# A change to a kernel

A Trainium2 kernel in Tile for eight cores. Each change is traced through the code before it is run; then its result is given, and at the end why.

## The reference

~~~python
import numpy as np
import jax
import jax.numpy as jnp
def _softmax(x, axis=-1):
    return jax.nn.softmax(x, axis=axis)
def _gelu(x):
    return jax.nn.gelu(x, approximate=True)
def _silu(x):
    return jax.nn.silu(x)
def _sigmoid(x):
    return jax.nn.sigmoid(x)
def _layernorm(x, axis=-1, eps=1e-05):
    m = jnp.mean(x, axis=axis, keepdims=True)
    v = jnp.var(x, axis=axis, keepdims=True)
    return (x - m) / jnp.sqrt(v + eps)
def _scatter_add(tgt, idx, src, axis=0):
    return tgt.at[idx].add(src)
def _segment_sum(src, seg, n):
    return jax.ops.segment_sum(src, seg, n)
kernel_name = 'mk_seq_postln_d1_jaxref_r8_fe6ef7'
def setup_float32(seed: int=0):
    np.random.seed(seed)
    _w = jnp.asarray
    def _L0_attn_setup():
        import jax, jax.numpy as jnp
        import numpy as np
        D = 128
        H = 16
        DH = D // H
        key = jax.random.key(0)
        ks = jax.random.split(key, 7)
        s = 0.02
        return {'z': jax.random.normal(ks[0], (8, 128, D), dtype=jnp.float32), 'ln_w': jnp.ones((D,), dtype=jnp.float32), 'ln_b': jnp.zeros((D,), dtype=jnp.float32), 'W_qkv': jax.random.normal(ks[1], (D, 3 * D), dtype=jnp.float32) * s, 'b_qkv': jnp.zeros((3 * D,), dtype=jnp.float32), 'W_proj': jax.random.normal(ks[2], (D, D), dtype=jnp.float32) * s, 'b_proj': jnp.zeros((D,), dtype=jnp.float32)}
    _L0_attn_in = _L0_attn_setup()
    def _L0_ffn_setup():
        import jax, jax.numpy as jnp
        import numpy as np
        D = 128
        N_EXP = 8
        TOP_K = 1
        key = jax.random.key(0)
        ks = jax.random.split(key, 7)
        s = 0.02
        return {'x': jax.random.normal(ks[0], (4, 256, D), jnp.float32), 'gate_w': jax.random.normal(ks[1], (D, N_EXP), jnp.float32) * s, 'gate_b': jnp.zeros((N_EXP,), jnp.float32), 'w1': jax.random.normal(ks[2], (N_EXP, D, 4 * D), jnp.float32) * s, 'b1': jnp.zeros((N_EXP, 4 * D), jnp.float32), 'w2': jax.random.normal(ks[3], (N_EXP, 4 * D, D), jnp.float32) * s, 'b2': jnp.zeros((N_EXP, D), jnp.float32)}
    _L0_ffn_in = _L0_ffn_setup()
    _d = {'L0_attn_z': _L0_attn_in['z'], 'L0_attn_ln_w': _L0_attn_in['ln_w'], 'L0_attn_ln_b': _L0_attn_in['ln_b'], 'L0_attn_W_qkv': _L0_attn_in['W_qkv'], 'L0_attn_b_qkv': _L0_attn_in['b_qkv'], 'L0_attn_W_proj': _L0_attn_in['W_proj'], 'L0_attn_b_proj': _L0_attn_in['b_proj'], 'L0_ffn_gate_w': _L0_ffn_in['gate_w'], 'L0_ffn_gate_b': _L0_ffn_in['gate_b'], 'L0_ffn_w1': _L0_ffn_in['w1'], 'L0_ffn_b1': _L0_ffn_in['b1'], 'L0_ffn_w2': _L0_ffn_in['w2'], 'L0_ffn_b2': _L0_ffn_in['b2']}
    _x0 = _d['L0_attn_z']
    _d['L0_attn_z'] = jax.random.normal(jax.random.fold_in(jax.random.key(0), 1), (8, 512, 128), dtype=_x0.dtype)
    del _x0
    return _d
def reference_float32(L0_attn_z, L0_attn_ln_w, L0_attn_ln_b, L0_attn_W_qkv, L0_attn_b_qkv, L0_attn_W_proj, L0_attn_b_proj, L0_ffn_gate_w, L0_ffn_gate_b, L0_ffn_w1, L0_ffn_b1, L0_ffn_w2, L0_ffn_b2):
    def _L0_attn_ref(z, ln_w, ln_b, W_qkv, b_qkv, W_proj, b_proj):
        import jax, jax.numpy as jnp
        import numpy as np
        D = 128
        H = 16
        DH = D // H
        b, n, d = z.shape
        mu = jnp.mean(z, axis=-1, keepdims=True)
        var = jnp.var(z, axis=-1, keepdims=True)
        zn = (z - mu) / jnp.sqrt(var + 1e-05) * ln_w + ln_b
        qkv = (zn @ W_qkv + b_qkv).reshape(b, n, 3, H, DH)
        q = qkv[:, :, 0].transpose(0, 2, 1, 3)
        k = qkv[:, :, 1].transpose(0, 2, 1, 3)
        v = qkv[:, :, 2].transpose(0, 2, 1, 3)
        scale = 1.0 / jnp.sqrt(jnp.asarray(DH, dtype=z.dtype))
        scores = jnp.einsum('bhqd,bhkd->bhqk', q, k) * scale
        attn = jax.nn.softmax(scores, axis=-1)
        msa = jnp.einsum('bhqk,bhkd->bhqd', attn, v)
        msa_cat = msa.transpose(0, 2, 1, 3).reshape(b, n, d)
        out = msa_cat @ W_proj + b_proj
        return z + out
    def _L0_ffn_ref(x, gate_w, gate_b, w1, b1, w2, b2):
        import jax, jax.numpy as jnp
        import numpy as np
        D = 128
        N_EXP = 8
        TOP_K = 1
        b, s, d = x.shape
        xf = x.reshape(-1, d)
        logits = xf @ gate_w + gate_b
        pb = jax.nn.softmax(logits, axis=-1)
        _, idx = jax.lax.top_k(pb, TOP_K)
        sel = jnp.any(idx[:, :, None] == jnp.arange(N_EXP)[None, None, :], axis=1)
        weights = pb * sel
        def expert_step(acc, params):
            w1e, b1e, w2e, b2e, wgt = params
            h = jax.nn.gelu(xf @ w1e + b1e, approximate=False)
            y = h @ w2e + b2e
            return (acc + wgt[:, None] * y, None)
        out0 = jnp.zeros_like(xf)
        out, _ = jax.lax.scan(expert_step, out0, (w1, b1, w2, b2, weights.T))
        return out.reshape(b, s, d)
    x = L0_attn_z
    x = _layernorm(x + _L0_attn_ref(x, L0_attn_ln_w, L0_attn_ln_b, L0_attn_W_qkv, L0_attn_b_qkv, L0_attn_W_proj, L0_attn_b_proj), axis=-1)
    x = _layernorm(x + _L0_ffn_ref(x, L0_ffn_gate_w, L0_ffn_gate_b, L0_ffn_w1, L0_ffn_b1, L0_ffn_w2, L0_ffn_b2), axis=-1)
    return x
_drawn_inputs = setup_float32
def setup_float32(seed=0):
    import zlib
    import numpy as np
    out = dict(_drawn_inputs(seed))
    spreads = {'L0_attn_ln_w': (1.0, 0.6),
     'L0_attn_ln_b': (0.0, 0.8),
     'L0_attn_b_qkv': (0.0, 0.665),
     'L0_attn_b_proj': (0.0, 0.1),
     'L0_ffn_gate_b': (0.0, 0.5),
     'L0_ffn_b1': (0.0, 0.8),
     'L0_ffn_b2': (0.0, 0.474)}
    factors = {'L0_attn_W_qkv': 8.0,
     'L0_attn_W_proj': 4.265,
     'L0_ffn_gate_w': 3.063,
     'L0_ffn_w1': 5.991,
     'L0_ffn_w2': 5.461}
    for name, (base, spread) in spreads.items():
        noise = np.random.default_rng([zlib.crc32(name.encode()), seed]).standard_normal(out[name].shape)
        drawn = base * np.exp(spread * noise) if base else spread * noise
        out[name] = jnp.asarray(drawn.astype(out[name].dtype))
    for name, factor in factors.items():
        out[name] = (out[name] * factor).astype(out[name].dtype)
    return out
def setup_inputs():
    return {k: jnp.asarray(v).astype(jnp.bfloat16) for k, v in setup_float32(0).items()}
def reference(**inputs):
    out = reference_float32(**{k: v.astype(jnp.float32) for k, v in inputs.items()})
    return jax.tree.map(lambda v: v.astype(jnp.bfloat16), out)
~~~

## The kernel

This version passes the check below.

~~~python
import numpy as np
from concourse import bass
from concourse import mybir
from concourse.masks import make_identity
dt = mybir.dt
AF = mybir.ActivationFunctionType
ALU = mybir.AluOpType
AX = mybir.AxisListType
ALPHA = 0.45
SUM_LO, SUM_HI = 1e-19, 1e19
SCALE = 8 ** -0.5
NWARM = 12
NWARM2 = 4
def input_shard_spec():
    return {"L0_attn_z": (("core_a", "core_b", "hbm"), None, None)}
def kernel(tc, ins, outs):
    nc = tc.nc
    f32, f32r, bf16 = dt.float32, dt.float32r, dt.bfloat16
    z = ins["L0_attn_z"]
    out = outs[0]
    with (
        tc.sbuf_pool(name="c", bufs=1) as cp,
        tc.sbuf_pool(name="w", bufs=2) as wp,
        tc.sbuf_pool(name="pp", bufs=8) as pp,
        tc.psum_pool(name="psS", bufs=2) as psS,
        tc.psum_pool(name="psA", bufs=2) as psA,
        tc.psum_pool(name="psM", bufs=2) as psM,
    ):
        def stile(name, shape=(128, 2, 512), dtype=f32):
            return psS.tile(list(shape), dtype, name=name, tag="s")
        def mtile(name, shape=(128, 512), dtype=f32):
            return psM.tile(list(shape), dtype, name=name, tag="m")
        def atile(name):
            return psA.tile([128, 512], f32, name=name, tag="a")
        with tc.manual_schedule():
            body(tc, nc, ins, out, z, cp, wp, pp, stile, mtile, atile)
def body(tc, nc, ins, out, z, cp, wp, pp, stile, mtile_, atile):
    alt = []
    def mtile(name, shape=(128, 512), dtype=dt.float32):
        return (alt[0] if alt else mtile_)(name, shape, dtype)
    f32, f32r, bf16 = dt.float32, dt.float32r, dt.bfloat16
    g_ = nc.gpsimd
    v_ = nc.vector
    a_ = nc.scalar
    pe = nc.tensor
    zt = cp.tile([128, 4, 128], bf16, name="zt")
    zr = z[0].rearrange("(p b) d -> p b d", b=4)
    nc.sync.dma_start(out=zt[:, 0:2], in_=zr[:, 0:2])
    a_.dma_start(out=zt[:, 2:4], in_=zr[:, 2:4])
    wqkv = cp.tile([128, 384], bf16, name="wqkv")
    a_.dma_start(out=wqkv[:], in_=ins["L0_attn_W_qkv"][:, :])
    a_.preload_act_table_set("natural_log_exp_and_others")
    lnc = cp.tile([128, 2], bf16, name="lnc")
    nc.sync.dma_start(out=lnc[:, 0:1], in_=ins["L0_attn_ln_w"][:].rearrange("(p o) -> p o", o=1))
    nc.sync.dma_start(out=lnc[:, 1:2], in_=ins["L0_attn_ln_b"][:].rearrange("(p o) -> p o", o=1))
    rows = cp.tile([1, 512], bf16, name="rows")
    nc.sync.dma_start(out=rows[:, 0:384], in_=ins["L0_attn_b_qkv"][:].rearrange("(o n) -> o n", o=1))
    mk = np.zeros((128, 16), np.float32)
    p = np.arange(128)
    r = (p % 32) // 8
    mk[:, 0] = (r == 1)
    mk[:, 1] = np.where(r == 3, 0.0, -3.0e38)
    mk[:, 2] = (r != 3)
    mk[:, 3] = (r == 2)
    mk[:, 4] = (r == 3)
    mk[:, 5:13] = np.arange(8, 0, -1)
    mk[:, 13] = np.where(r == 3, ALPHA, -ALPHA)
    mk[:, 14] = np.where(r == 3, -ALPHA, 0.0)
    mk[:, 15] = np.where(r == 3, 0.0, 1 - ALPHA)
    mkd = nc.inline_tensor(mk, name="mk")
    mks = cp.tile([128, 16], f32, name="mks")
    nc.sync.dma_start(out=mks[:], in_=mkd[:, :])
    negw = mks[:, 5:13]
    nc.sync.dma_start(out=rows[:, 384:512], in_=ins["L0_attn_b_proj"][:].rearrange("(o n) -> o n", o=1))
    grow = cp.tile([1, 8], bf16, name="grow")
    nc.sync.dma_start(out=grow[:], in_=ins["L0_ffn_gate_b"][:].rearrange("(o n) -> o n", o=1))
    wpj = cp.tile([128, 128], bf16, name="wpj")
    nc.sync.dma_start(out=wpj[:], in_=ins["L0_attn_W_proj"][:, :])
    gw = cp.tile([128, 8], bf16, name="gw")
    nc.sync.dma_start(out=gw[:], in_=ins["L0_ffn_gate_w"][:, :])
    b1 = cp.tile([8, 512], bf16, name="b1")
    nc.sync.dma_start(out=b1[:], in_=ins["L0_ffn_b1"][:, :])
    b2 = cp.tile([8, 128], bf16, name="b2")
    nc.sync.dma_start(out=b2[:], in_=ins["L0_ffn_b2"][:, :])
    w1 = cp.tile([128, 8, 512], bf16, name="w1")
    nc.sync.dma_start(out=w1[:], in_=ins["L0_ffn_w1"][:, :, :].rearrange("e d f -> d e f"))
    w2 = cp.tile([128, 8, 4, 128], bf16, name="w2")
    nc.sync.dma_start(out=w2[:], in_=ins["L0_ffn_w2"][:, :, :].rearrange("e (c p) d -> p e c d", p=128))
    wu = cp.tile([128, 512], bf16, name="wu")
    v_.memset(wu[:], 0.0)
    eps_t = cp.tile([128, 1], f32, name="eps_t")
    v_.memset(eps_t[:], 1e-5)
    ones_b = cp.tile([1, 128], bf16, name="ones_b")
    v_.memset(ones_b[:], 1.0)
    ones_r = cp.tile([128, 2], f32r, name="ones_r")
    v_.memset(ones_r[:].bitcast(f32), 1.0)
    idf = cp.tile([128, 128], f32, name="idf")
    make_identity(nc, idf[:])
    wps = atile("wps")
    def warm(n):
        for _ in range(4 * n):
            pe.matmul(wps[:, 0:128], lhsT=wu[:, 0:128], rhs=wu[:, 0:128], start=True, stop=True)
    warm(NWARM)
    bq = cp.tile([1, 16, 4, 8], bf16, name="bq")
    bk = cp.tile([1, 16, 4, 8], bf16, name="bk")
    wq = cp.tile([128, 16, 4, 8], bf16, name="wq")
    wk = cp.tile([128, 16, 4, 8], bf16, name="wk")
    def spread(eng, dst, src, P):
        eng.tensor_copy(
            dst[:], src.rearrange("p (h d) -> p h d", d=8).unsqueeze(2).broadcast_to([P, 16, 4, 8]))
    vpad = cp.tile([128, 8, 8, 136], f32r, name="vpad")
    def vpad_init(b):
        c = 64 if b % 2 == 0 else 0
        g_.memset(vpad[:, b].bitcast(f32), 0.0)
        g_.memset(vpad[:, b, :, c:c + 8].bitcast(f32), 1.0)
    vpad_init(0)
    spread(g_, bk, rows[:, 128:256], 1)
    spread(g_, bq, rows[:, 0:128], 1)
    for b in (2, 4, 6):
        vpad_init(b)
    def rstd(rs, var, scale=1.0):
        lv = wp.tile(list(rs.shape), f32, name="lv")
        a_.activation(lv[:], var, AF.Ln, bias=eps_t[:, 0:1], scale=scale)
        a_.activation(rs, lv[:], AF.Exp, scale=-0.5)
    st = cp.tile([128, 4, 6], f32, name="st")
    mv = cp.tile([128, 4, 2], f32, name="mv")
    rs = cp.tile([128, 4], f32, name="rs")
    for b in range(4):
        v_.bn_stats(st[:, b, :], zt[:, b, :])
    for b in range(4):
        v_.bn_aggr(mv[:, b, :], st[:, b, :])
    rstd(rs[:], mv[:, :, 1])
    spread(v_, wk, wqkv[:, 128:256], 128)
    spread(v_, wq, wqkv[:, 0:128], 128)
    lnf = cp.tile([128, 2], f32, name="lnf")
    v_.tensor_copy(lnf[:], lnc[:])
    nmr = cp.tile([128, 4], f32, name="nmr")
    v_.scalar_tensor_tensor(nmr[:], mv[:, :, 0], -1.0, rs[:], op0=ALU.mult, op1=ALU.mult)
    zh = cp.tile([128, 4, 128], f32, name="zh")
    znh = cp.tile([128, 512], bf16, name="znh")
    znl = cp.tile([128, 512], bf16, name="znl")
    H2 = [slice(0, 256), slice(256, 512)]
    zps = [mtile("zps0"), mtile("zps1")]
    for b in range(4):
        if b % 2 == 0:
            v_.tensor_scalar(zh[:, b, :], zt[:, b, :], mv[:, b, 0:1], rs[:, b:b + 1],
                             op0=ALU.subtract, op1=ALU.mult)
        else:
            a_.activation(zh[:, b, :], zt[:, b, :], AF.Identity, bias=nmr[:, b:b + 1], scale=rs[:, b:b + 1])
    for b in range(4):
        pe.transpose(zps[b // 2][:, 128 * (b % 2):128 * (b % 2) + 128], zh[:, b, :], idf[:])
    qa = cp.tile([128, 4, 512], bf16, name="qa")
    ka = cp.tile([128, 4, 512], bf16, name="ka")
    bcol = cp.tile([128, 4, 2], f32, name="bcol")
    bqs = cp.tile([128, 4], f32, name="bqs")
    def lw(w_, g):
        return w_[:].rearrange("p h r d -> p (h r d)")[:, 128 * g:128 * g + 128]
    def qk_bias(g, bps):
        for i, (w_, b_) in enumerate(((wq, bq), (wk, bk))):
            o = bps[:, 2 * g + i:2 * g + i + 1]
            pe.matmul(o, lhsT=lw(w_, g), rhs=lnc[:, 1:2], start=True, stop=False)
            pe.matmul(o, lhsT=lw(b_, g), rhs=ones_b[:, 0:1], start=False, stop=True)
    def qk_one(w_, g):
        t = mtile("qk")
        pe.matmul(t[:], lhsT=lw(w_, g), rhs=znh[:], start=True, stop=False)
        pe.matmul(t[:], lhsT=lw(w_, g), rhs=znl[:], start=False, stop=True)
        return t
    def qk_chain(g, kp, qp, fast, mid=None):
        mx = wp.tile([128, 4], f32, name="mx")
        kt = wp.tile([128, 512], f32, name="kt")
        qt = wp.tile([128, 512], f32, name="qt")
        kh = wp.tile([128, 512], bf16, name="kh")
        qh = wp.tile([128, 512], bf16, name="qh")
        if fast:
            a_.activation(qt[:], qp, AF.Identity, bias=bqs[:, g:g + 1], scale=SCALE)
            a_.activation(qh[:], qt[:], AF.Copy, scale=mks[:, 0:1])
        v_.tensor_reduce(mx[:, 0:1], kp, axis=AX.X, op=ALU.min)
        v_.tensor_reduce(mx[:, 1:2], kp, axis=AX.X, op=ALU.max)
        v_.tensor_scalar(mx[:, 2:3], mx[:, 0:1], mks[:, 13:14], ba[:, g:g + 1], op0=ALU.mult, op1=ALU.add)
        v_.scalar_tensor_tensor(mx[:, 3:4], mx[:, 1:2], mks[:, 14:15], mx[:, 2:3], op0=ALU.mult, op1=ALU.add)
        if fast:
            a_.activation(kt[:], kp, AF.Identity, bias=mx[:, 3:4], scale=mks[:, 2:3])
        else:
            v_.tensor_scalar(qt[:], qp, SCALE, bqs[:, g:g + 1], op0=ALU.mult, op1=ALU.add)
            v_.tensor_scalar(kt[:], kp, mks[:, 2:3], mx[:, 3:4], op0=ALU.mult, op1=ALU.add)
            v_.tensor_scalar(qh[:], qt[:], mks[:, 0:1], None, op0=ALU.mult)
        v_.scalar_tensor_tensor(qa[:, g, :], qt[:], mks[:, 1:2], qh[:], op0=ALU.max, op1=ALU.subtract)
        if mid:
            mid()
        v_.tensor_scalar(kh[:], kt[:], mks[:, 3:4], None, op0=ALU.mult)
        v_.tensor_tensor(ka[:, g, :], kt[:], kh[:], op=ALU.subtract)
    ba = cp.tile([128, 4], f32, name="ba")
    def bias_cols(bps, gs):
        n = gs.stop - gs.start
        v_.tensor_copy(bcol[:, gs], bps[:, 2 * gs.start:2 * gs.stop].rearrange("p (g i) -> p g i", i=2))
        v_.tensor_scalar(bqs[:, gs], bcol[:, gs, 0], SCALE, None, op0=ALU.mult)
        v_.tensor_scalar(ba[:, gs], bcol[:, gs, 1], mks[:, 15:16], None, op0=ALU.mult)
    bps0 = atile("bps0")
    qk_bias(0, bps0)
    k0 = stile("k0")
    q0 = stile("q0")
    for h in range(2):
        t = H2[h]
        a_.activation(znh[:, t], zps[h][:, 0:256], AF.Copy, scale=lnf[:, 0:1])
        v_.scalar_tensor_tensor(znl[:, t], zps[h][:, 0:256], lnf[:, 0:1], znh[:, t], op0=ALU.mult, op1=ALU.subtract)
        if h == 0:
            bias_cols(bps0, slice(0, 1))
        for zz in (znh, znl):
            for dst, w_ in ((k0, wk), (q0, wq)):
                pe.matmul(dst[:, 0, t], lhsT=lw(w_, 0), rhs=zz[:, t], start=(zz is znh), stop=(zz is znl))
    bps1 = atile("bps1")
    for g in range(1, 4):
        qk_bias(g, bps1)
    qk_chain(0, k0[:, 0, :], q0[:, 0, :], True, lambda: bias_cols(bps1, slice(1, 4)))
    vps = atile("vps")
    for b in range(4):
        o = vps[:, 128 * b:128 * b + 128]
        pe.matmul(o, lhsT=znh[:, 128 * b:128 * b + 128], rhs=wqkv[:, 256:384], start=True, stop=False)
        pe.matmul(o, lhsT=znl[:, 128 * b:128 * b + 128], rhs=wqkv[:, 256:384], start=False, stop=True)
    def v_put(hf):
        v_.tensor_copy(
            vpad[:].rearrange("p (b f) h c -> p f b h c", f=2)[:, hf, :, :, 64 * hf:64 * hf + 8],
            vps[:].rearrange("p (b f h d) -> p f b h d", f=2, h=8, d=8)[:, hf])
    v_put(0)
    qk1 = qk_one(wk, 1), qk_one(wq, 1)
    wps2 = atile("wps2")
    def warm2(n):
        for _ in range(4 * n):
            pe.matmul(wps2[:, 0:128], lhsT=wu[:, 0:128], rhs=wu[:, 0:128], start=True, stop=True)
    warm2(NWARM2)
    for b in (1, 3, 5, 7):
        vpad_init(b)
    wpf = cp.tile([128, 128], f32, name="wpf")
    wpc = cp.tile([128, 128], f32, name="wpc")
    bcs = cp.tile([128, 128], f32, name="bcs")
    gbs = cp.tile([128, 8], f32, name="gbs")
    gwf = cp.tile([128, 8], f32, name="gwf")
    base = cp.tile([128, 4, 128], f32, name="base")
    baseT = cp.tile([128, 512], f32, name="baseT")
    idb = cp.tile([128, 128], bf16, name="idb")
    wm = cp.tile([128, 2], f32, name="wm")
    vbc = cp.tile([128, 128], f32, name="vbc")
    for dst, srct in ((wpf, wpj), (gwf, gw), (idb, idf)):
        g_.tensor_copy(dst[:], srct[:])
    for b in range(4):
        g_.tensor_scalar(base[:, b, :], zt[:, b, :], mv[:, b, 0:1], 2.0, op0=ALU.subtract, op1=ALU.mult)
    def prep_a():
        bp = mtile("bp")
        pe.matmul(bp[:, 0:1], lhsT=wqkv[:, 256:384], rhs=lnc[:, 1:2], start=True, stop=False)
        pe.matmul(bp[:, 0:1], lhsT=rows[:, 256:384], rhs=ones_b[:, 0:1], start=False, stop=True)
        v_.tensor_copy(vbc[:], bp[:, 0:1].broadcast_to([128, 128]))
        v_.tensor_reduce(wm[:, 0:1], wpf[:], axis=AX.X, op=ALU.add)
        v_.tensor_scalar(wm[:, 0:1], wm[:, 0:1], 1.0 / 128, None, op0=ALU.mult)
        v_.tensor_scalar(wpc[:], wpf[:], wm[:, 0:1], None, op0=ALU.subtract)
    def prep_b():
        bp2 = mtile("bp2")
        pe.matmul(bp2[:, 0:128], lhsT=vbc[:], rhs=wpf[:], start=True, stop=False)
        pe.matmul(bp2[:, 0:128], lhsT=ones_b[:], rhs=rows[:, 384:512], start=False, stop=True)
        pe.matmul(bp2[:, 128:136], lhsT=ones_b[:], rhs=grow[:], start=True, stop=True)
        v_.tensor_copy(gbs[:], bp2[:, 128:136])
        v_.tensor_reduce(wm[:, 1:2], bp2[:, 0:128], axis=AX.X, op=ALU.add)
        v_.tensor_scalar(wm[:, 1:2], wm[:, 1:2], 1.0 / 128, None, op0=ALU.mult)
        v_.tensor_scalar(bcs[:], bp2[:, 0:128], wm[:, 1:2], None, op0=ALU.subtract)
        for b in range(4):
            g_.tensor_tensor(base[:, b, :], base[:, b, :], bcs[:], op=ALU.add)
    def prep_c():
        bt = mtile("bt")
        for b in range(4):
            pe.transpose(bt[:, 128 * b:128 * b + 128], base[:, b, :], idf[:])
        v_.tensor_copy(baseT[:], bt[:])
    ms = cp.tile([128, 512], f32, name="ms")
    rr = cp.tile([128, 512], f32, name="rr")
    def norm0(av0, h):
        t = H2[h]
        v_.reciprocal(rr[0:64, t], av0[64:128, t])
        v_.tensor_tensor(ms[0:64, t], av0[0:64, t], rr[0:64, t], op=ALU.mult)
    lr = cp.tile([64, 512], f32, name="lr")
    xT = cp.tile([128, 512], f32, name="xT")
    sq = cp.tile([128, 512], f32r, name="sq")
    rs2 = cp.tile([128, 4], f32, name="rs2")
    rb = cp.tile([128, 4], bf16, name="rb")
    lg = cp.tile([128, 4, 8], f32, name="lg")
    lm = cp.tile([128, 4], f32, name="lm")
    eq = cp.tile([128, 4, 8], f32, name="eq")
    em = cp.tile([128, 4], f32, name="em")
    sel = cp.tile([128, 4, 8], bf16, name="sel")
    ex = cp.tile([128, 4, 8], f32, name="ex")
    es = cp.tile([128, 4], f32, name="es")
    pb = cp.tile([128, 4], f32, name="pb")
    xn = cp.tile([128, 512], bf16, name="xn")
    selT = cp.tile([8, 512], bf16, name="selT")
    sm = cp.tile([128, 2, 8, 256], bf16, name="sm")
    xe = cp.tile([128, 2, 8, 256], bf16, name="xe")
    hh = cp.tile([128, 2, 4, 256], bf16, name="hh")
    hm = cp.tile([128, 2, 8, 4, 256], bf16, name="hm")
    x = cp.tile([128, 4, 128], f32, name="x")
    x2 = cp.tile([128, 4, 128], f32, name="x2")
    st3 = cp.tile([128, 4, 6], f32, name="st3")
    mv3 = cp.tile([128, 4, 2], f32, name="mv3")
    rs3 = cp.tile([128, 4], f32, name="rs3")
    mine = cp.tile([128, 4, 128], bf16, name="mine")
    nh = cp.tile([128, 4], f32, name="nh")
    v_.memset(nh[:], -0.5)
    T = {}
    def n1(h, av1):
        t = H2[h]
        a_.activation(lr[:, t], av1[0:64, 0:256], AF.Ln)
        a_.activation(rr[64:128, t], lr[:, t], AF.Exp, scale=-1.0)
        v_.tensor_tensor(ms[64:128, t], av1[64:128, 0:256], rr[64:128, t], op=ALU.mult)
    def n2(h):
        t = H2[h]
        pT = mtile("pT")
        pe.matmul(pT[:, 0:256], lhsT=wpc[:], rhs=ms[:, t], start=True, stop=True)
        v_.tensor_tensor(xT[:, t], pT[:, 0:256], baseT[:, t], op=ALU.add)
    def n3(h, again=False):
        t = H2[h]
        v_.tensor_tensor(sq[:, t], xT[:, t], xT[:, t], op=ALU.mult)
        gps = T["g", h] if again else mtile("gps")
        T["g", h] = gps
        for b in range(2):
            tb = slice(256 * h + 128 * b, 256 * h + 128 * b + 128)
            pe.matmul(gps[:, 16 * b:16 * b + 8], lhsT=xT[:, tb], rhs=gwf[:], start=True, stop=True)
        for b in range(2):
            tb = slice(256 * h + 128 * b, 256 * h + 128 * b + 128)
            pe.matmul(gps[:, 16 * b + 8:16 * b + 10], lhsT=sq[:, tb], rhs=ones_r[:], start=True, stop=True)
    def b8(ap):
        return ap.unsqueeze(2).broadcast_to([128, 2, 8])
    def n4a(h, on_act):
        bs = slice(2 * h, 2 * h + 2)
        gv = T["g", h][:, 0:32].rearrange("p (b e) -> p b e", e=16)
        if on_act:
            rstd(rs2[:, bs], gv[:, :, 8], scale=1.0 / 128)
        else:
            ve = wp.tile([128, 2], f32, name="ve")
            v_.tensor_scalar(ve[:], gv[:, :, 8], 1.0 / 128, 1e-5, op0=ALU.mult, op1=ALU.add)
            g_.tensor_tensor(rs2[:, bs], ve[:], nh[:, bs], op=ALU.pow)
    def n4b(h):
        bs = slice(2 * h, 2 * h + 2)
        gv = T["g", h][:, 0:32].rearrange("p (b e) -> p b e", e=16)
        for b in range(2 * h, 2 * h + 2):
            v_.scalar_tensor_tensor(lg[:, b], gv[:, b - 2 * h, 0:8], rs2[:, b:b + 1], gbs[:],
                                    op0=ALU.mult, op1=ALU.add)
        v_.tensor_copy(rb[:, bs], rs2[:, bs])
        v_.tensor_reduce(lm[:, bs], lg[:, bs], axis=AX.X, op=ALU.max)
        for b in range(2 * h, 2 * h + 2):
            v_.scalar_tensor_tensor(eq[:, b], lg[:, b], lm[:, b:b + 1], negw, op0=ALU.is_ge, op1=ALU.mult)
        v_.tensor_reduce(em[:, bs], eq[:, bs], axis=AX.X, op=ALU.max)
        v_.tensor_tensor(sel[:, bs], eq[:, bs], b8(em[:, bs]), op=ALU.is_equal)
        v_.tensor_tensor(ex[:, bs], lg[:, bs], b8(lm[:, bs]), op=ALU.subtract)
    def n5(h):
        t = H2[h]
        rbp = mtile("rbp")
        for b in range(2):
            pe.matmul(rbp[:, 128 * b:128 * b + 128],
                      lhsT=rb[:, 2 * h + b:2 * h + b + 1].broadcast_to([128, 128]), rhs=idb[:],
                      start=True, stop=True)
        v_.tensor_tensor(xn[:, t], rbp[:, 0:256], xT[:, t], op=ALU.mult)
    SB = {}
    def n6p(h, ep, tile=None):
        sb = mtile("sb")[:] if tile is None else tile
        SB[h, ep] = sb
        for e in range(2):
            for b in range(2):
                pe.matmul(sb[:, 256 * e + 128 * b:256 * e + 128 * b + 128],
                          lhsT=sel[:, 2 * h + b, 2 * ep + e:2 * ep + e + 1].broadcast_to([128, 128]), rhs=idb[:],
                          start=True, stop=True)
    def n6c(h, ep, on_act):
        sv = SB[h, ep].rearrange("p (e t) -> p e t", e=2)
        if on_act:
            a_.copy(sm[:, h, 2 * ep:2 * ep + 2, :], sv)
        else:
            v_.tensor_copy(sm[:, h, 2 * ep:2 * ep + 2, :], sv)
    def n6x(h, ep):
        es_ = slice(2 * ep, 2 * ep + 2)
        xb = xn[:, H2[h]].unsqueeze(1).broadcast_to([128, 2, 256])
        v_.tensor_tensor(xe[:, h, es_, :], sm[:, h, es_, :], xb, op=ALU.mult)
    def n7(h, on_act):
        stp = mtile("stp", (8, 256), bf16)
        for b in range(2):
            pe.transpose(stp[:, 128 * b:128 * b + 128], sel[:, 2 * h + b, :], idb[:])
        if on_act:
            a_.copy(selT[:, H2[h]], stp[:])
        else:
            v_.tensor_copy(selT[:, H2[h]], stp[:])
    def l1(h, c2, es_):
        for e in es_:
            for c in range(2):
                f = 128 * (2 * c2 + c)
                pe.matmul(T["h", h, c2][:, 256 * c:256 * c + 256], lhsT=w1[:, e, f:f + 128], rhs=xe[:, h, e, :],
                          start=(e == 0 and c == 0), stop=False)
    def l1_end(h, c2):
        for c in range(2):
            f = 128 * (2 * c2 + c)
            pe.matmul(T["h", h, c2][:, 256 * c:256 * c + 256], lhsT=b1[:, f:f + 128], rhs=selT[:, H2[h]],
                      start=False, stop=(c == 1))
        a_.activation(hh[:, h, 2 * c2:2 * c2 + 2, :].rearrange("p c t -> p (c t)"), T["h", h, c2][:], AF.Gelu)
    def xback(h):
        xps = mtile("xps")
        for b in range(2):
            k = 2 * h + b
            pe.transpose(xps[:, 128 * b:128 * b + 128], xT[:, 128 * k:128 * k + 128], idf[:])
        for b in range(2):
            k = 2 * h + b
            a_.activation(x[:, k, :], xps[:, 128 * b:128 * b + 128], AF.Copy, scale=rs2[:, k:k + 1])
    def prob_a(h):
        bs = slice(2 * h, 2 * h + 2)
        a_.activation(ex[:, bs], ex[:, bs], AF.Exp)
    def prob_b(h):
        bs = slice(2 * h, 2 * h + 2)
        v_.tensor_reduce(es[:, bs], ex[:, bs], axis=AX.X, op=ALU.add)
        v_.reciprocal(pb[:, bs], es[:, bs])
    def l2_start(h):
        for b in range(2):
            k = 2 * h + b
            yp = T["y", k] = atile("yp")
            pe.matmul(yp[:, 0:128], lhsT=selT[:, 128 * k:128 * k + 128], rhs=b2[:], start=True, stop=False)
    EARLY = (0, 1, 2)
    PE_LAST = 7
    EORD = (0, 1, 2, 3, 5, 6, 4, 7)
    def l2_mask(h, c2, e):
        eng = g_ if e in (4, 7) else v_
        cs = slice(2 * c2, 2 * c2 + 2)
        eng.tensor_tensor(hm[:, h, e, cs, :], hh[:, h, cs, :],
                          sm[:, h, e, :].unsqueeze(1).broadcast_to([128, 2, 256]), op=ALU.mult)
    def l2_mm(h, c2, e, bs=(0, 1)):
        for c in (2 * c2, 2 * c2 + 1):
            for b in bs:
                pe.matmul(T["y", 2 * h + b][:, 0:128], lhsT=hm[:, h, e, c, 128 * b:128 * b + 128],
                          rhs=w2[:, e, c, :], start=False, stop=(c == 3 and e == PE_LAST))
    def fin(k, on_act):
        v_.scalar_tensor_tensor(x2[:, k, :], T["y", k][:, 0:128], pb[:, k:k + 1], x[:, k, :], op0=ALU.mult, op1=ALU.add)
        v_.bn_stats(st3[:, k, :], x2[:, k, :])
        v_.bn_aggr(mv3[:, k, :], st3[:, k, :])
        r3 = rs3[:, k:k + 1]
        if on_act:
            rstd(r3, mv3[:, k, 1:2])
        else:
            v_.tensor_scalar(r3, mv3[:, k, 1:2], 1e-5, None, op0=ALU.add)
            g_.tensor_tensor(r3, r3, nh[:, 0:1], op=ALU.pow)
    def fin2(k):
        v_.tensor_scalar(mine[:, k, :], x2[:, k, :], mv3[:, k, 0:1], rs3[:, k:k + 1],
                         op0=ALU.subtract, op1=ALU.mult)
    tiles = []
    for g in range(2):
        for hp in range(2):
            for kb in range(4):
                tiles.append((None, g, hp, kb))
    for h in range(2):
        for g in (2, 3):
            for hp in range(2):
                for kp in range(2):
                    tiles.append((h, g, hp, kp))
    NT = len(tiles)
    S = {}
    av = {}
    def emit_s(t):
        h, g, hp, k = tiles[t]
        S[t] = stile("s")
        if h is None:
            todo = [(jj, slice(0, 512), k, slice(0, 512)) for jj in range(2)]
        else:
            todo = [(jj, slice(256 * i, 256 * i + 256), 2 * k + i, H2[h]) for i in range(2) for jj in range(2)]
        for jj, o, kb, qs in todo:
            j = 2 * hp + jj
            pe.matmul(S[t][:, jj, o], lhsT=ka[32 * j:32 * j + 32, g, 128 * kb:128 * kb + 128],
                      rhs=qa[32 * j:32 * j + 32, g, qs], start=True, stop=True, tile_position=(32 * j, 0))
    def emit_av(t, pt, acc=None):
        h, g, hp, k = tiles[t]
        first = t in (0, 16, 24)
        last = t in (15, 23, 31)
        if first:
            av[h] = (acc or atile)(f"av{h}")
        hf = g // 2
        n = 512 if h is None else 256
        todo = [(jj, slice(0, 512), k) for jj in range(2)] if h is None else \
            [(jj, slice(256 * i, 256 * i + 256), 2 * k + i) for jj in range(2) for i in range(2)]
        for i, (jj, o, kb) in enumerate(todo):
            h8 = (4 * g + 2 * hp + jj) % 8
            pe.matmul(av[h][:, 0:n],
                      lhsT=vpad[:, 2 * kb + hf].rearrange("p h c -> p (h c)")[:, 128 * h8:128 * h8 + 128],
                      rhs=pt[:, jj, o], start=(first and i == 0), stop=(last and i == len(todo) - 1))
    qp = {}
    def put(k, v):
        qp[k] = v
    hooks = {
        0: [lambda: qk_chain(1, qk1[0][:], qk1[1][:], False), lambda: v_put(1)],
        4: [lambda: put("k2", qk_one(wk, 2))],
        5: [lambda: put("q2", qk_one(wq, 2)), lambda: qk_chain(2, qp["k2"][:], qp["q2"][:], False)],
        9: [lambda: put("k3", qk_one(wk, 3))],
        11: [lambda: put("q3", qk_one(wq, 3)), lambda: qk_chain(3, qp["k3"][:], qp["q3"][:], False)],
        15: [prep_a],
        17: [prep_b, lambda: norm0(av[None], 0)],
        20: [prep_c, lambda: norm0(av[None], 1)],
        26: [lambda: n1(0, av[0])],
        28: [lambda: guard(0)],
        29: [lambda: n4a(0, True), lambda: n4b(0)],
    }
    pre = {
        0: [lambda: warm2(2)],
        1: [lambda: warm2(2)],
        28: [lambda: n2(0)],
        29: [lambda: n3(0)],
    }
    good = cp.tile([128, 2, 512], bf16, name="good")
    flg = cp.tile([128, 1], bf16, name="flg")
    flag = cp.tile([1, 1], dt.int32, name="flag")
    ones_c = cp.tile([128, 1], bf16, name="ones_c")
    v_.memset(ones_c[:], 1.0)
    def guard(h):
        t = H2[h]
        g_.tensor_scalar(good[:, 0, t], rr[:, t], SUM_LO, None, op0=ALU.is_ge)
        g_.tensor_scalar(good[:, 1, t], rr[:, t], SUM_HI, None, op0=ALU.is_le)
    def guard_p():
        cnt = mtile("cnt")
        T["cnt"] = cnt
        for b in range(4):
            for i in range(2):
                pe.matmul(cnt[:, 0:1], lhsT=good[:, i, 128 * b:128 * b + 128], rhs=ones_c[:],
                          start=(b + i == 0), stop=(b + i == 4))
        v_.tensor_scalar(flg[:], cnt[:, 0:1], 1023.5, None, op0=ALU.is_ge)
    def guard_q():
        cnt = T["cnt"]
        pe.matmul(cnt[0:1, 8:9], lhsT=flg[:], rhs=ones_c[:], start=True, stop=True)
        v_.tensor_scalar(flag[:], cnt[0:1, 8:9], 127.5, None, op0=ALU.is_lt)
    def redo():
        hints = dict(hint_engines=())
        mxs = cp.tile([128, 16], f32, name="mxs")
        mxr = cp.tile([128, 16], f32, name="mxr")
        part = cp.tile([128, 4, 4, 4, 8], bf16, name="part")
        pt_ = pp.tile([128, 2, 512], f32r, name="pt")
        zc = wu
        vc = pp.tile([128, 2, 512], f32r, name="pt")[:].rearrange("p a b -> p (a b)")
        alt.append(stile)
        qc = cp.tile([128, 512], bf16, name="qc")
        kc = cp.tile([128, 512], bf16, name="kc")
        g_.memset(part[:], 0.0)
        with tc.For_i(0, 4, **hints) as g:
            gs = bass.ds(g, 1)
            qg = qa[:, gs, :].rearrange("p o q -> p (o q)")
            kg = ka[:, gs, :].rearrange("p o q -> p (o q)")
            v_.tensor_scalar(qc[:], qg, mks[:, 2:3], None, op0=ALU.mult)
            v_.tensor_copy(kc[:], kg)
            for qb in range(4):
                for hp in range(2):
                    st_ = stile("smax")
                    for jj in range(2):
                        r_ = slice(64 * hp + 32 * jj, 64 * hp + 32 * jj + 32)
                        pe.matmul(st_[:, jj, :],
                                  lhsT=qc[r_, 128 * qb:128 * qb + 128], rhs=kc[r_, :], start=True, stop=True,
                                  tile_position=(64 * hp + 32 * jj, 0))
                    v_.tensor_reduce(mxs[:, 4 * qb + 2 * hp:4 * qb + 2 * hp + 2], st_[:], axis=AX.X, op=ALU.max)
            v_.tensor_copy(mxr[:], mxs[:])
            mv_ = mxr[:].rearrange("p (b j) -> p b j", j=4)
            for i in range(3):
                v_.tensor_copy(part[:, :, :, 3, i], mv_)
                v_.tensor_tensor(mv_, mv_, part[:, :, :, 3, i], op=ALU.subtract)
            v_.tensor_scalar(kg, kc[:], mks[:, 2:3], mks[:, 4:5], op0=ALU.mult, op1=ALU.subtract)
            tp = mtile("tp", (128, 512), bf16)
            for qb in range(4):
                pe.transpose(tp[:, 128 * qb:128 * qb + 128],
                             part[:, qb].rearrange("p j r d -> p (j r d)"), idb[:])
            v_.tensor_tensor(qg, qc[:], tp[:], op=ALU.add)
        a_.preload_act_table_set("natural_log_exp_and_others")
        acc = mtile_("acc", (128, 512), f32)
        def half(hf, kb):
            v_.tensor_copy(kc[:, 0:256].rearrange("p (g k) -> p g k", g=2),
                           ka[:, 2 * hf:2 * hf + 2, bass.ds(kb * 128, 128)])
            v_.tensor_copy(vc, vpad[:].rearrange("p (k f) h c -> p k f (h c)", f=2)[
                :, bass.ds(kb, 1), hf, 0:1024].rearrange("p o c -> p (o c)"))
            for g in range(2):
                for hp in range(2):
                    st_ = stile("s2")
                    for jj in range(2):
                        r_ = slice(64 * hp + 32 * jj, 64 * hp + 32 * jj + 32)
                        pe.matmul(st_[:, jj, :], lhsT=kc[r_, 128 * g:128 * g + 128], rhs=qa[r_, 2 * hf + g, :],
                                  start=True, stop=True, tile_position=(64 * hp + 32 * jj, 0))
                    a_.activation(pt_[:], st_[:], AF.Exp)
                    for jj in range(2):
                        h8 = 4 * g + 2 * hp + jj
                        pe.matmul(acc[:], lhsT=vc[:, 128 * h8:128 * h8 + 128],
                                  rhs=pt_[:, jj, :], start=False, stop=False)
        for hf in range(2):
            pe.matmul(acc[:], lhsT=zc[:, 0:128], rhs=zc[:], start=True, stop=False)
            with tc.For_i(0, 4, **hints) as kb:
                half(hf, kb)
            pe.matmul(acc[:], lhsT=zc[:, 0:128], rhs=zc[:], start=False, stop=True)
            for h in range(2):
                if hf == 0:
                    norm0(acc, h)
                else:
                    n1(h, acc[:, H2[h]])
        for h in range(2):
            n2(h)
            n3(h, h == 1)
            n4a(h, False)
        n4b(0)
        n5(0)
        n7(0, False)
        for ep in range(4):
            n6p(0, ep)
            n6c(0, ep, False)
            n6x(0, ep)
        prob_a(0)
        a_.preload_act_table(AF.Gelu)
        T["h", 0, 0] = stile("hpr")[:, 0, :]
        l1(0, 0, range(8))
        l1_end(0, 0)
        l1(0, 1, EARLY)
        alt.clear()
    emit_s(0)
    emit_s(1)
    warm2(4)
    PT = {}
    for t in range(NT):
        PT[t] = pp.tile([128, 2, 512], f32r, name="pt")
        a_.activation(PT[t][:], S[t][:], AF.Exp)
        if t + 2 < NT:
            emit_s(t + 2)
        for f in pre.get(t, ()):
            f()
        if t % 2 == 0 and t > 0:
            emit_av(t - 2, PT[t - 2])
            emit_av(t - 1, PT[t - 1])
        for f in hooks.get(t, ()):
            f()
    emit_av(NT - 2, PT[NT - 2])
    n5(0)
    sbt = stile("sbt")
    n6p(0, 0, sbt[:, 0, :])
    n6p(0, 1, sbt[:, 1, :])
    emit_av(NT - 1, PT[NT - 1])
    T["h", 0, 0] = stile("hp")[:, 0, :]
    T["h", 0, 1] = atile("hpa")[:]
    n6c(0, 0, True)
    n6x(0, 0)
    prob_a(0)
    n6c(0, 1, True)
    n6x(0, 1)
    n6p(0, 2)
    n1(1, av[1])
    guard(1)
    n6c(0, 2, True)
    a_.preload_act_table(AF.Gelu)
    n6x(0, 2)
    l1(0, 0, (0, 1, 2, 3))
    n6p(0, 3)
    n6c(0, 3, False)
    n6x(0, 3)
    n2(1)
    l1(0, 0, (4, 5, 6))
    n7(0, True)
    guard_p()
    l1(0, 0, (7,))
    n3(1)
    guard_q()
    bad = nc.values_load(flag[0:1, 0:1], min_val=0, max_val=1)
    n4a(1, False)
    l1(0, 1, EARLY[:2])
    l1_end(0, 0)
    l1(0, 1, EARLY[2:])
    with tc.If(bad > 0):
        redo()
    for e in range(8):
        l2_mask(0, 0, e)
        if e == 2:
            n4b(1)
    l1(0, 1, range(len(EARLY), 8))
    l1_end(0, 1)
    n5(1)
    l2_start(0)
    for e in EORD[:4]:
        l2_mm(0, 0, e)
    n6p(1, 0)
    n6c(1, 0, True)
    for e in EORD[4:]:
        l2_mm(0, 0, e)
    n6p(1, 1)
    n6c(1, 1, True)
    for e in range(8):
        l2_mask(0, 1, e)
    n6x(1, 0)
    n6x(1, 1)
    for e in EORD[:4]:
        l2_mm(0, 1, e)
    n6p(1, 2)
    n6c(1, 2, True)
    n6x(1, 2)
    n6p(1, 3)
    n6c(1, 3, True)
    n6x(1, 3)
    prob_b(0)
    for e in EORD[4:]:
        l2_mm(0, 1, e)
    n7(1, True)
    xback(0)
    T["h", 1, 0] = stile("hp")[:, 0, :]
    T["h", 1, 1] = stile("hp")[:, 0, :]
    l1(1, 0, range(8))
    l1_end(1, 0)
    ev = [cp.tile([128, 8, 128 * n], bf16, name=f"ev{i}") for i, n in enumerate((2, 2))]
    with tc.collective(replica_groups=[list(range(8))], shared_outs=[t[:] for t in ev], sems=3) as cc:
        def send(i, h, lo, n):
            cc.remote_dma_broadcast_einops(ev[h][:, :, lo:lo + n],
                                           mine[:, 2 * h:2 * h + 2, :].rearrange("p b d -> p (b d)")[:, lo:lo + n],
                                           remote_sem=cc.sems[i], repeat="R p f -> S p R f")
        def store(h):
            orr = out.rearrange("r (p b) d -> p r (b d)", b=4)[:, :, 256 * h:256 * h + 256]
            for q, eng in enumerate((nc.sync, nc.scalar)):
                eng.dma_start(out=orr[:, 4 * q:4 * q + 4], in_=ev[h][:, 4 * q:4 * q + 4, :])
        for b in range(2):
            fin(b, False)
        for b in range(2):
            fin2(b)
        for e in range(8):
            l2_mask(1, 0, e)
        send(0, 0, 0, 256)
        l1(1, 1, range(8))
        l1_end(1, 1)
        a_.preload_act_table_set("natural_log_exp_and_others")
        prob_a(1)
        xback(1)
        for e in range(8):
            l2_mask(1, 1, e)
        prob_b(1)
        l2_start(1)
        for e in EORD:
            l2_mm(1, 0, e)
        for b in range(2):
            for e in EORD:
                l2_mm(1, 1, e, (b,))
        cc.wait_inc(cc.sems[0], 16, acquire=[ev[0][:]])
        store(0)
        for b in range(2):
            fin(2 + b, True)
            fin2(2 + b)
            send(1 + b, 1, 128 * b, 128)
        for b in range(2):
            cc.wait_inc(cc.sems[1 + b], 16, acquire=[ev[1][:, :, 128 * b:128 * b + 128]])
        store(1)
~~~

## The check

Each version is built for the chip and then run in the instruction-level simulator with its race detector on. The run must end, and the outputs must be finite and agree with the reference within bounds. A version can fail by a data race, a semaphore race, a deadlock, NaN or inf, wrong values, a read of memory that it has not written, or a refusal by the build. The simulator fills memory that was never written with NaN and refuses most reads of bytes that still belong to an earlier tile. Tile gives a tile its slot at its first write; tiles of one tag take their slots in the order in which the code first writes them, while other ready work may be reordered; a deadlock over slots is found when the kernel is built.

## Change 1, to the kernel above

~~~diff
--- before.py
+++ after.py
@@ -6,7 +6,7 @@
 AF = mybir.ActivationFunctionType
 ALU = mybir.AluOpType
 AX = mybir.AxisListType
-ALPHA = 0.45
+ALPHA = 2.5
 SUM_LO, SUM_HI = 1e-19, 1e19
 SCALE = 8 ** -0.5
 NWARM = 12
@@ -653,11 +653,11 @@
     l1(0, 0, (7,))
     n3(1)
     guard_q()
-    bad = nc.values_load(flag[0:1, 0:1], min_val=0, max_val=1)
     n4a(1, False)
     l1(0, 1, EARLY[:2])
     l1_end(0, 0)
     l1(0, 1, EARLY[2:])
+    bad = nc.values_load(flag[0:1, 0:1], min_val=0, max_val=1)
     with tc.If(bad > 0):
         redo()
     for e in range(8):
~~~

### Trace

1. The hunks in order.
   - `ALPHA = 0.45` becomes `2.5`. It reaches columns 13, 14 and 15 of `mk`, and through them `mx`, `kt`, `ka` and `ba`. No shape, tag or bank changes.
   - `bad = nc.values_load(flag[0:1, 0:1], ...)` moves from before `n4a(1, False)` to just before `tc.If(bad > 0)`. It reads the 4 bytes of `flag`.

2. Moved load: does anything need `bad` earlier, or rewrite `flag` in between? `flag` is written only in `guard_q()`, by `v_.tensor_scalar(flag[:], ...)`, still ahead of the load. Between the two places stand `n4a(1, False)` (writes `ve`, `rs2`), `l1(0, 1, ...)` (PSUM) and `l1_end(0, 0)` (`hh`). None touches `flag`, and `bad` is first used by the `If`. None of these instructions waits for the branch, so no cycle arises. Closed.

3. What does ALPHA mean? For replicas r = 0, 1, 2, column 13 is -ALPHA, column 14 is 0 and column 15 is 1-ALPHA, so `kt` = (k+bias) - ALPHA·(kmin+bias). For r = 3, column 2 is 0 and `kt` = -ALPHA·(kmax-kmin), while `qa` holds max(q,0). The score becomes s - ALPHA·U, where U = Σ max(q·kmin, q·kmax) over 8 dims, an upper bound on s. Softmax is unchanged in exact arithmetic; only the range moves.

4. How far does it move? `W_qkv` has spread 0.02·8 = 0.16. With ln_w² averaging about 2, the token-dependent variance of q or k is about 128·0.0256·2 = 6.6, a deviation of 2.6; biases add about 1.6. Over 512 keys the extremes lie about 8 from the centre. With |q| near 2.4, U is about 0.354·8·2.4·8 = 54. The largest s is about 26. At 0.45 the exponent peaks near 26 - 24 = 2, which is harmless. At 2.5 it is near 26 - 135 = -109.

5. Can fp32 hold that? exp(-87) is about the smallest normal value and exp(-103) about the smallest subnormal. A typical row near -109 gives zero for its best key; rows with larger |q| lie far lower. With 16 heads and 512 queries, many denominators in `av` are zero, or so small that the reciprocal exceeds 3.4e38.

6. Follow the zeros. `norm0` runs `v_.reciprocal(rr[0:64, t], av0[64:128, t])`, giving inf, then `ms = av0 * rr` gives 0·inf = NaN. In the other half `n1` takes `AF.Ln` of zero, -inf, and `AF.Exp` with scale -1 gives inf; the Trainium skill's ScalarE page says special inputs return per-function results and does not raise. `n2` carries NaN through `wpc` into `xT`, then into `gps`, `rs2`, `lg`, `xn` and `xe`. All of this precedes the branch.

7. Does the guard see it? `is_le` against 1e19 is false for inf, so `good[:, 1]` holds 0, `cnt` falls below 1023.5, `flg` is 0 there and `flag` becomes 1. `redo()` runs.

8. Would `redo()` restore the outputs? `qc` zeroes r = 3, which is finite; `ka` is finite, with k' up to about 30. The loop trips g = 0..3 compute the row maximum, split it into three bf16 parts, and place them against -1 rows of `ka`. `acc` opens with start=True, trips kb = 0..3 accumulate, and `norm0`/`n1` rewrite all of `rr` and `ms`. `xT`, `rs2`, `xn`, `sm`, `xe`, `selT`, `hh[:, 0, 0:2]` and `ex` for half 0 are rewritten. `l1(0, 1, EARLY)` restarts its bank with start=True at e = 0, c = 0, so on a chip stale NaN in PSUM is overwritten: the skill's PSUM page says `first_mm` clears the bits and later writes overwrite. Half 1 takes `n4b(1)` and `n5(1)` afterwards. The hi/lo split keeps errors near 200·2^-17, about 0.002. Final values look recoverable.

9. Weighing. The load move is harmless. The new ALPHA forces underflow on practically every schedule, with inf in `rr` and NaN in `ms` long before the fallback. The check names finite outputs; whether it halts on an intermediate inf is not settled by printed lines. On a chip the fallback appears able to deliver finite outputs otherwise. The earliest possible fault is the inf of `norm0`, so the forecast is non-finite values on the way, with a pass as the alternative if only outputs are examined.

Verdict before the run: it produces NaN or inf (chance of passing: 37 in 100).

### Result

The version produced NaN or inf.

~~~text
concourse.bass_interp.WorkerFailure: Worker process crashed during simulation: 1 (exit code 1), 2 (exit code 1), 3 (exit code 1), 4 (exit code 1), 5 (exit code 1), 6 (exit code 1), 7 (exit code 1), 8 (exit code 1)
Worker 1 raised bass_rust.NonfiniteError: rr_369 has 13520 nonfinite elements, 82.51953125%
(The other workers' errors are in this exception's `raised`, and on stderr.)
~~~

## Why change 1 failed

Another version passed the same check. Against the failing version:

~~~diff
--- before.py
+++ after.py
@@ -6,7 +6,7 @@
 AF = mybir.ActivationFunctionType
 ALU = mybir.AluOpType
 AX = mybir.AxisListType
-ALPHA = 2.5
+ALPHA = 0.45
 SUM_LO, SUM_HI = 1e-19, 1e19
 SCALE = 8 ** -0.5
 NWARM = 12
@@ -605,6 +605,7 @@
         T["h", 0, 0] = stile("hpr")[:, 0, :]
         l1(0, 0, range(8))
         l1_end(0, 0)
+        pe.matmul(T["h", 0, 1], lhsT=zc[:, 0:128], rhs=zc[:], start=False, stop=True)
         l1(0, 1, EARLY)
         alt.clear()
     emit_s(0)
~~~

`rr` stopped the run. 13520 elements at 82.51953125 % make 16384 = 64 × 256, one half-slice; likely the one written by `v_.reciprocal(rr[0:64, t], av0[64:128, t])` in `norm0`. The other writer, in `n1`, runs only after `lr` would have held the -inf of the Ln.

From the code, each exponent is s - ALPHA·U, where U sums max(q·kmin, q·kmax) and bounds s from above. With `ALPHA = 2.5` that shift is so deep that Exp returns zero, or nearly so, for every key of most head-and-query pairs. The ones columns of `vpad` therefore sum to about zero, and the reciprocal overflows to inf. The message shows that a non-finite intermediate tile can end the run, even one that a later branch would rewrite.

The hunk restoring `ALPHA = 0.45` cures it, since the shift again keeps the sums in range. The added matmul stands inside `redo()`, after these writes of `rr`, and the passing version keeps the moved load, so neither can account for the cure. The same `norm0` line stands in the passing kernel, protected only by that constant.

By the code, inf fails `op=ALU.is_le` against `SUM_HI`, so `flag` becomes 1 and `redo()` subtracts true row maxima and rewrites `rr`, `ms` and `xT` (not run). By the code this path would on a chip recompute the affected values, but no run shown here reaches it.

On a chip. Only the checker objects to this; by the code and the pages no harm to the result on a chip follows (not run).

The trace in hindsight. Steps 4 to 6 decided it: the deeper shift, zero sums, then inf out of the reciprocal in `norm0`. Step 4 rests on estimated magnitudes; the reported 82.5 % bears out step 5's many zero or tiny denominators without fixing the -109 of step 4. Step 9 left open whether the check halts on an intermediate inf; the result settles that it does, at `rr`, before `ms` or the branch is judged. That the recovery in step 8 yields right values remains not run. The moved load of step 2 plays no part in the message.

To carry over. When a constant that shifts a softmax exponent changes, estimate the largest shifted score against fp32's underflow near -87 to -103, and follow the first reciprocal of the sums: this simulator rejects its inf even where a guarded branch would recompute it.
